# A change to a kernel

A Trainium2 kernel in raw Bass. Each change is traced through the code before it is run; then its result is given, and at the end why.

## The inputs

From the reference program:

~~~python
kernel_name = 'mk_conv_preact_d4_conv_nhwc256_a6b0e0'
~~~

The reference program's inputs, by name, type and shape:

~~~text
x: float32 [1, 64, 64, 256]
L0_conv_W1: float32 [256, 256, 1, 1]
L0_conv_W3: float32 [256, 256, 3, 3]
L0_conv_W5: float32 [256, 256, 5, 5]
L0_conv_Wdw: float32 [768, 1, 3, 3]
L0_conv_Wproj: float32 [256, 256, 1, 1]
L0_conv_temperature: float32 [8, 1, 1]
L1_conv_w1: float32 [3, 3, 256, 256]
L1_conv_b1: float32 [256]
L1_conv_w2: float32 [3, 3, 256, 256]
L1_conv_b2: float32 [256]
L2_conv_offset_w: float32 [3, 3, 256, 27]
L2_conv_offset_b: float32 [1, 1, 1, 27]
L2_conv_dcn_weight: float32 [256, 256, 3, 3]
L3_conv_mask_h: float32 [8, 64, 64]
L3_conv_mask_w: float32 [8, 64, 64]
L3_conv_Wq: float32 [256, 256]
L3_conv_bq: float32 [256]
L3_conv_Wk: float32 [256, 256]
L3_conv_bk: float32 [256]
L3_conv_Wv: float32 [256, 256]
L3_conv_bv: float32 [256]
L3_conv_Wlepe: float32 [5, 5, 1, 256]
L3_conv_blepe: float32 [256]
L3_conv_Wo: float32 [256, 256]
L3_conv_bo: float32 [256]
~~~

## The kernel

This version passes the check below. Parts that the changes do not touch are left out, as marked.

~~~python
import numpy as np
import concourse.bass as bass
from concourse import mybir
from contextlib import ExitStack
F32, F32R, F16 = mybir.dt.float32, mybir.dt.float32r, mybir.dt.float16
I32 = mybir.dt.int32
ALU = mybir.AluOpType
ACT = mybir.ActivationFunctionType
AX = mybir.AxisListType
ds = bass.ds
P = 128
SIDE = 64
PX = SIDE * SIDE
C = 256
CB = C // P
GROUP = 8
CH = 512
ROWS = CH // SIDE
NCH = PX // CH
HEADS, HD = 8, 32
HPB = P // HD
PAD5 = SIDE + 4
PAD3 = SIDE + 2
class Names:
# ... lines 25 to 28 left out
    def ps(self, name, shape, dt=F32):
        return self.stack.enter_context(self.nc.psum_tensor(f"{self.stage}_{name}", shape, dt))
# ... lines 31 to 38 left out
        self.stats = n.sb("gn_stats", [P, CB, NCH, 6])
# ... lines 40 to 44 left out
        self.scale = n.sb("gn_scale", [P, CB])
        self.shift = n.sb("gn_shift", [P, CB])
        self.step = n.sem("gn_step")
# ... lines 48 to 101 left out
VW = HD
# ... lines 103 to 110 left out
WINO_SLOTS = 4
# ... lines 112 to 127 left out
    for u, (blk, pair) in enumerate(units):
# ... lines 129 to 142 left out
        if step in ("sums", "turn"):
# ... lines 144 to 188 left out
        start, _, engine, step = min((max(clock[engine], ready(step, *q[0])), place, engine, step)
                                     for engine, steps in queues.items()
                                     for place, (step, q) in enumerate(steps.items()) if q)
        at = queues[engine][step].pop(0)
# ... lines 193 to 195 left out
def conv_qkv(nc, x_dram, gm_dram, wq_dram, wk_dram, wv_dram, wdw_dram, heads_dram, pick_dram, ident_dram, q_dram,
             parts_dram, vt_dram):
    with ExitStack() as stack:
# ... lines 199 to 214 left out
        vt = stage[:, :].rearrange("p (h m c) -> p h m c", h=HPB, c=VW)
        gm = n.sb("group_mean", [P, P])
        ident = n.sb("ident", [P, P])
# ... lines 218 to 271 left out
        with nc.Block() as block:
# ... lines 273 to 311 left out
            def _(pe):
                pe.wait_ge(consts, 16 * CONSTS)
                gn.tensor_join(pe, pb[:, 0, 0:CB * 2], gm[:, :])
                def piece(i, part):
                    u, h = divmod(i, 2)
                    blk, pair = units[u]
                    side = taps_x(blk)
                    ib, e = divmod(part, 2)
                    slot = (2 * u + ib) % WINO_SLOTS
# ... lines 321 to 368 left out
                def turn(j, at):
                    if j == 0:
                        pe.wait_ge(united, len(normed_halves))
                    if at != ON_TENSOR:
                        pe.wait_ge(deep, at + 1)
                    for c in range(TC):
                        if at == ON_TENSOR:
                            pe.wait_ge(m_copied, copies_of_conv + c + 1)
                        if j:
                            pe.wait_ge(v_kept, TC * (j - 1) + c + 1)
                        for t in range(TC):
                            mm = pe.transpose(pb[:, c, t * P:(t + 1) * P],
                                              work[:, at % 2, c * CH + t * P:c * CH + (t + 1) * P], ident[:, :])
                        mm.then_inc(v_turned, 1)
# ... lines 383 to 405 left out
            def _(act):
# ... lines 407 to 446 left out
                def keep_v(j, at):
# ... lines 448 to 453 left out
                    for c in range(TC):
# ... lines 455 to 457 left out
                        act.activation(vt[:, :, c * TC:(c + 1) * TC, :].rearrange("p h m c -> p m h c"),
                                       pb[:, c, :].rearrange("p (m h c) -> p m h c", h=HPB, c=HD), ACT.Identity).then_inc(v_kept, 1)
                        act.wait_ge(v_kept, k + 1)
                        act.dma_start(out[blk[1], :, :, m * (TC * VW):(m + 1) * (TC * VW)].rearrange("h p (m c) -> p h m c", c=VW),
                                      vt[:, :, c * TC:(c + 1) * TC, :]).then_inc(v_stored, 16)
                for step, *at in order:
# ... lines 464 to 466 left out
                    elif step == "out" and units[at[0] // 2][1]:
# ... lines 468 to 471 left out
                        act.activation(minus[:, i % 2, :], pm[:, i % 2, 1, :], ACT.Identity).then_inc(m_copied, 1)
# ... lines 473 to 481 left out
                    elif step == "diagonal":
# ... lines 483 to 485 left out
                        act.activation(work[:, ON_TENSOR % 2, c * CH:(c + 1) * CH], pm[:, c // 2, c % 2, :],
                                       ACT.Identity).then_inc(m_copied, 1)
# ... lines 488 to 491 left out
            def _(dve):
                count = 0
# ... lines 494 to 512 left out
                def weights(u, ib):
                    blk, pair = units[u]
# ... lines 515 to 519 left out
                    slot = (2 * u + ib) % WINO_SLOTS
                    up_, down, a = ring[:, slot, 0, 0:w], ring[:, slot, 1, 0:w], even[:, 0:w]
                    dve.wait_ge(raw_loaded, 32 * (i + 1))
                    first = up(combine(a, even[:, w:2 * w], p * p, a))
                    slot_free(dve, u)
                    if taps_x(blk) == 5:
                        odd_sum = up(combine(down, odd[:, w:2 * w], p * p, odd[:, 0:w]))
                        dve.wait_ge(own, first)
# ... lines 528 to 581 left out
                def out(i):
                    nonlocal copies, plus_read
                    u, h = divmod(i, 2)
                    blk, pair = units[u]
# ... lines 586 to 601 left out
                    if pair == 1:
                        dve.tensor_tensor(y[0], top, m, ALU.add).then_inc(m_read, 1)
# ... lines 604 to 627 left out
                def tap(at, k):
# ... lines 629 to 637 left out
                    if t == 4:
                        if kind == 0:
                            dve.wait_ge(q_loaded, 16 * (ob + 1))
                        else:
                            dve.wait_ge(own, count)
# ... lines 643 to 663 left out
                def unit_half(j, at):
                    dve.wait_ge(deep, at + 1)
                    dve.wait_ge(spread, j + 1)
                    dve.scalar_tensor_tensor(out=work[:, at % 2, :], in0=work[:, at % 2, :], scalar=UNIT_SCALE,
                                             in1=pb[:, :, :].rearrange("p c n -> p (c n)"), op0=ALU.mult,
                                             op1=ALU.mult).then_inc(united, 1)
# ... lines 670 to 703 left out
NNB = 3
# ... lines 705 to 707 left out
MT = PX // P
def attention(nc, parts_dram, vt_dram, temp_dram, o_dram, sum_dram, ahead):
    with ExitStack() as stack:
# ... lines 711 to 715 left out
        TS = 4
# ... lines 717 to 725 left out
        scale, shift = affine[:, :, 0], affine[:, :, 1]
# ... lines 727 to 738 left out
        added = n.sem("exps_added")
# ... lines 740 to 749 left out
        with nc.Block() as block:
            @block.sync
            def _(sp):
                sp.dma_start(temp[:, :], temp_dram).then_inc(temp_loaded, 16)
                def load(head, s):
                    at = head * HD
                    for i, (a, b) in enumerate(((0, 0), (0, 1), (1, 0), (1, 1))):
                        part = slice(i * HD, (i + 1) * HD)
                        sp.dma_start(qs[part, s, :], parts_dram[0, a, ds(at, HD), :]).then_inc(loaded[s], 16)
                        sp.dma_start(ks[part, s, :], parts_dram[1, b, ds(at, HD), :]).then_inc(loaded[s], 16)
                    sp.dma_start(vs[s][:, :, :].rearrange("p m c -> p (m c)"),
                                 vt_dram[ds(head, 1), :, :].rearrange("h p n -> (h p) n")).then_inc(v_loaded[s], 16)
                def store(head, nb, slot):
                    sp.wait_ge(pv_free, head * NNB + (nb + 3))
                    for c in range(PARTS):
                        sp.dma_start(o_dram[nb * PARTS + c, ds(head, 1), :, :].rearrange("h c n -> (h c) n"),
                                     out[c * HD:(c + 1) * HD, slot, :]).then_inc(stored[slot], 16)
                    sp.dma_start(sum_dram[ds(head, 1), nb, :, :].rearrange("h c n -> (h c) n"),
                                 out[PARTS * HD:PARTS * HD + PARTS, slot, :]).then_inc(stored[slot], 16)
# ... lines 769 to 787 left out
            def _(pe):
# ... lines 789 to 798 left out
                def total(g, slot, i, c):
                    if c == 0:
                        pe.wait_ge(added, g * (FOURS * ADDS) + (1 + (i + 1) * ADDS))
                    pe.matmul(pv[PARTS * HD:P, slot, 0:QC], pick[:, c, :], four[:, i % TS, c, :],
                              start=i == 0 and c == 0, stop=i == FOURS - 1 and c == PARTS - 1).then_inc(totaled, 1)
                def tiles(g, s, nb, s_next, nb_next, next_loaded=None):
                    slot = (s * NNB + nb) % 2
# ... lines 806 to 826 left out
                pe.wait_ge(added, 1)
# ... lines 828 to 846 left out
            def _(act):
                rate = act.alloc_register("exp_scale")
                def exp(g, slot, mt):
                    act.activation(e[:, mt % R, :, :], sc[:, mt % 2, :, 0:QC], ACT.Exp, scale=rate,
                                   bias=cur[:, slot, 1:2]).then_inc(exped, 1)
                def body(g, slot):
                    act.reg_load(rate, scale[0:1, ds(g, 1)].bitcast(I32))
                    act.wait_ge(cur_ready, g + 1)
                    for mt in range(MT):
                        act.wait_ge(scored, g * MT + (mt + 1))
                        if not isinstance(g, int) or g * MT + mt >= R:
                            act.wait_ge(summed, g * MT + (mt + 1 - R))
                            act.wait_ge(added, g * (FOURS * ADDS) + (adds_until(mt) - R // FOUR * ADDS))
                        exp(g, slot, mt)
# ... lines 861 to 866 left out
                for mt in range(LAG - 2):
                    act.wait_ge(scored, NG * MT + mt + 1)
                    act.wait_ge(summed, NG * MT + mt + 1 - R)
                    act.wait_ge(added, NG * FOURS * ADDS + adds_until(mt) - R // FOUR * ADDS)
                    exp(NG, 0, mt)
            @block.vector
            def _(dve):
                dve.wait_ge(temp_loaded, 16)
                dve.tensor_scalar(scale, temp[:, :], 1.0 / (UNIT_SCALE * UNIT_SCALE), None, ALU.mult).then_inc(tstep, 1)
                dve.tensor_scalar(shift, temp[:, :], -1.0, None, ALU.mult).then_inc(tstep, 1)
# ... lines 877 to 879 left out
                dve.tensor_scalar(temp[:, :], shift, -1.0, SCORE_RANGE, ALU.mult, ALU.add).then_inc(tstep, 1)
# ... lines 881 to 886 left out
                dve.memset(four[:, TS - 1, :, :], 0.0).then_inc(added, 1)
                for i in range(2):
                    dve.memset(spare[:, i:i + 1], 0.0).then_inc(pv_free, 1)
                def put(g, slot):
                    dve.tensor_copy(cur[:, slot, :], affine[:, ds(g, 1), :].rearrange("p g a -> p (g a)")).then_inc(cur_ready, 1)
                def add(g, i):
                    t = four[:, i % TS, :, :]
                    at = (i * FOUR) % R
                    done = g * (FOURS * ADDS) + (1 + i * ADDS)
                    dve.wait_ge(exped, g * MT + (i * FOUR + 2))
                    if not isinstance(g, int) or g or i >= TS:
                        dve.wait_ge(totaled, g * (FOURS * PARTS) + (i - TS + 1) * PARTS + PARTS)
                    dve.tensor_tensor(t, e[:, at, :, :], e[:, at + 1, :, :], ALU.add).then_inc(added, 1)
                    for k in (2, 3):
                        dve.wait_ge(exped, g * MT + (i * FOUR + k + 1))
                        dve.wait_ge(added, done + (k - 1))
                        dve.tensor_tensor(t, t, e[:, at + k, :, :], ALU.add).then_inc(added, 1)
                def move(g, slot):
                    dve.wait_ge(totaled, g * (FOURS * PARTS) + (FOURS * PARTS + PARTS))
                    if not isinstance(g, int) or g >= 2:
                        dve.wait_ge(stored[slot], (g - slot) * (8 * STORES))
                    rows = slice(0, PARTS * HD + PARTS)
                    dve.tensor_copy(out[rows, slot, :], pv[rows, slot, 0:QC]).then_inc(pv_free, 1)
                def group(g, slot):
                    for i in range(FOURS):
                        add(g, i)
                        if i == 1:
                            move(g - 1, 1 - slot)
                            put(g + 1, 1 - slot)
# ... lines 916 to 933 left out
def project(nc, o_dram, sum_dram, w_dram, spread_dram, X, gn):
    with ExitStack() as stack:
# ... lines 936 to 945 left out
        ps = n.ps("ps", [P, 2, CB, CH])
# ... lines 947 to 952 left out
        step = n.sem("step")
        projected = n.sem("projected")
        added = n.sem("added")
# ... lines 956 to 965 left out
        with nc.Block() as block:
# ... lines 967 to 977 left out
            def _(dve):
                def add(c):
                    dve.wait_ge(projected, c + 1)
                    for ob in range(CB):
                        xs = X[:, ob, c * CH:(c + 1) * CH]
                        dve.tensor_tensor(xs, ps[:, c % 2, ob, :], xs, ALU.add).then_inc(added, 1)
                    dve.wait_ge(added, CB * (c + 1))
                    for ob in range(CB):
                        gn.chunk_stats(dve, X, ob, c)
# ... lines 987 to 995 left out
                for i, (j, b) in enumerate(units):
# ... lines 997 to 999 left out
                    dve.tensor_tensor(o[:, b, begin:end], o[:, b, begin:end], ps_i[:, i % 4, skip:QC],
                                      ALU.mult).then_inc(step, 1)
# ... lines 1002 to 1009 left out
            def _(pe):
# ... lines 1011 to 1019 left out
                for c in range(NCH):
# ... lines 1021 to 1026 left out
                    if c >= 2:
                        pe.wait_ge(added, 2 * (c - 1))
# ... lines 1029 to 1040 left out
def covariance_gate(nc, gm, eye_dram, w1_dram, b1_dram, w2_dram, b2_dram, X, gn, gn_after):
    with ExitStack() as stack:
# ... lines 1043 to 1067 left out
        at = {}
# ... lines 1069 to 1073 left out
        with nc.Block() as block:
# ... lines 1075 to 1083 left out
            def _(dve):
# ... lines 1085 to 1141 left out
                dve.tensor_scalar(new[:, 0, :], new[:, 0, :], 1.0, None, ALU.add).then_inc(new_ready, 1)
                dve.tensor_tensor(new[:, 1, :], gate, gn.shift[:, :], ALU.mult).then_inc(new_ready, 1)
# ... lines 1144 to 1147 left out
                dve.tensor_scalar(X[:, 1, :], X[:, 1, :], new[:, 0, 1:2], new[:, 1, 1:2], ALU.mult, ALU.add).then_inc(x_ready, 1)
# ... lines 1149 to 1196 left out
            def _(act):
# ... lines 1198 to 1200 left out
                for b in range(CB):
                    act.activation(xc[:, b, :].rearrange("p (y x) -> p y x", x=CROP),
                                   padded(X[:, b, :], SIDE)[:, lo:lo + CROP, lo:lo + CROP], ACT.Identity,
                                   scale=gn.scale[:, b:b + 1], bias=gn.shift[:, b:b + 1]).then_inc(crop, 1)
# ... lines 1205 to 1212 left out
TAPS = 9
TAB = SIDE + 2
TILES = PX // P
OM = 3 * TAPS
def offsets_and_table(nc, gm, ident, ow_dram, ob_dram, base_dram, table_dram, X, IDX, CW, gn, ahead):
    with ExitStack() as stack:
# ... lines 1219 to 1231 left out
        pos, floor, over = (n.sb(k, [P, 2, TILES, TAPS]) for k in ("position", "floor", "over"))
# ... lines 1233 to 1238 left out
        ps_o = n.ps("ps_o", [P, 2, CH])
        ps_t = n.ps("ps_t", [P, 2, CH])
# ... lines 1241 to 1252 left out
        turned = n.sem("turned")
        xt_ready = n.sem("xt_ready")
        kept = [n.sem(f"kept{i}") for i in range(2)]
# ... lines 1256 to 1264 left out
        with nc.Block() as block:
            @block.sync
            def _(sp):
# ... lines 1268 to 1271 left out
                with sp.Fori(0, NCH // 2) as i:
                    for u in range(2):
                        sp.wait_ge(xt_ready, i * 4 + 2 * (u + 1))
                        for q in range(4):
                            dy, dx = divmod(q, 2)
                            for r in range(2):
                                lines = corner[q, ds(i * (2 * ROWS) + (u * ROWS + r + 1 - dy), ROWS // 2, 2), 1 - dx:1 - dx + SIDE, :]
                                sp.dma_start(lines.rearrange("y x c -> x y c"),
                                             xt[r * SIDE:(r + 1) * SIDE, u, :, :]).then_inc(kept[u], 16)
                for u in range(2):
                    sp.wait_ge(kept[u], 16 * 8 * NCH // 2)
# ... lines 1283 to 1304 left out
            def _(act):
                gn.scalar_std(act)
                act.wait_ge(gn.ready, 1)
                for c in range(NCH):
                    for b in range(CB):
                        at = slice(c * CH, (c + 1) * CH)
                        act.activation(xn[:, b, at], X[:, b, at], ACT.Identity, scale=gn.scale[:, b:b + 1],
                                       bias=gn.shift[:, b:b + 1]).then_inc(normed, 1)
                        act.activation(inside(xh, b, c), padded(X[:, b, at], SIDE), ACT.Identity,
                                       scale=gn.scale[:, b:b + 1], bias=gn.shift[:, b:b + 1]).then_inc(high, 1)
                for t in range(2 * NCH):
                    act.wait_ge(turned, t + 1)
                    c, j = divmod(t, 2)
                    if c >= 2:
                        act.wait_ge(kept[c % 2], 16 * 8 * (c // 2))
                    act.activation(xt[:, c % 2, 2 * j:2 * j + 2, :].rearrange("p t c -> p (t c)"), ps_t[:, t % 2, :],
                                   ACT.Identity).then_inc(xt_ready, 1)
# ... lines 1322 to 1326 left out
            def _(pe):
# ... lines 1328 to 1330 left out
                def turn(t):
                    if t >= 2:
                        pe.wait_ge(xt_ready, t - 1)
                    for j in range(2):
                        for b in range(CB):
                            mm = pe.transpose(ps_t[:, t % 2, (j * CB + b) * P:(j * CB + b + 1) * P],
                                              xn[:, b, (2 * t + j) * P:(2 * t + j + 1) * P], ident[:, :])
                    mm.then_inc(turned, 1)
                def turn_om(c):
                    pe.wait_ge(om_ready, c + 1)
                    for t in range(4 * c, 4 * c + 4):
                        h, i = divmod(t, HB)
                        mm = pe.transpose(ps_m[:, h, i * OM:(i + 1) * OM], om[:, c % 2, (t - 4 * c) * P:(t - 4 * c + 1) * P],
                                          ident[0:OM, 0:OM])
                    mm.then_inc(om_turned, 1)
                for c in range(NCH):
# ... lines 1347 to 1349 left out
                    for b in range(CB):
                        for t in range(TAPS):
                            for w, xs in ((owh, xh), (owh, xl), (owl, xh)):
                                mm = pe.matmul(ps_o[0:OM, c % 2, :], w[:, b, t * OM:(t + 1) * OM],
                                               padded(xs[:, b, :], PAD3)[:, c * ROWS + t // 3:c * ROWS + t // 3 + ROWS, t % 3:t % 3 + SIDE],
                                               start=b == 0 and t == 0 and xs is xh and w is owh,
# ... lines 1356 to 1359 left out
                    for t in range(2 * c, 2 * c + 2):
                        turn(t)
                turn_om(NCH - 1)
            @block.vector
            def _(dve):
                gn.vector_affine(dve, ps_gn[:, :])
                dve.wait_ge(loaded, 16 * 3)
                for i, (part, src) in enumerate(((owh, ow), (owl, ow))):
                    if part is owh:
# ... lines 1369 to 1380 left out
                def positions(h):
                    t = half(h)
                    dve.wait_ge(om_turned, NCH // 2 * (h + 1))
                    dve.tensor_copy(omt[:, t, :].rearrange("p t m -> p (t m)"), ps_m[:, h, 0:HB * OM]).then_inc(omt_ready, 1)
                    dve.wait_ge(omt_ready, h + 1)
                    made(dve.tensor_tensor(pos[:, :, t, :], omt[:, t, 0:2 * TAPS].rearrange("p t (a k) -> p k t a", k=2),
                                           base[:, :, :].rearrange("p k (t a) -> p k t a", a=TAPS)[:, :, t, :], ALU.add))
                    made(dve.tensor_scalar(pos[:, :, t, :], pos[:, :, t, :], 0.0, float(SIDE + 1), ALU.max, ALU.min))
                    made(dve.tensor_copy(whole[:, :, t, :], pos[:, :, t, :]))
                    made(dve.tensor_copy(floor[:, :, t, :], whole[:, :, t, :]))
                    made(dve.tensor_tensor(over[:, :, t, :], floor[:, :, t, :], pos[:, :, t, :], ALU.is_gt))
                    made(dve.tensor_tensor(floor[:, :, t, :], floor[:, :, t, :], over[:, :, t, :], ALU.subtract))
                    V.up(dve.tensor_tensor(frac[:, 1, :, t, :], pos[:, :, t, :], floor[:, :, t, :], ALU.subtract))
                    made(dve.scalar_tensor_tensor(out=row_index[:, t, :], in0=floor[:, 0, t, :], scalar=float(TAB),
                                                  in1=floor[:, 1, t, :], op0=ALU.mult, op1=ALU.add))
                    V.up(dve.tensor_copy(IDX[:, :].rearrange("p (t a) -> p t a", a=TAPS)[:, t, :], row_index[:, t, :]))
                    made(dve.tensor_scalar(frac[:, 0, :, t, :], frac[:, 1, :, t, :], -1.0, 1.0, ALU.mult, ALU.add))
                def weights(h):
                    t = half(h)
                    dve.wait_ge(masked, h + 1)
                    for k in range(2):
                        V.up(dve.tensor_tensor(rows_w[:, k, t, :], frac[:, k, 0, t, :], mask[:, t, :], ALU.mult))
                    dve.wait_ge(V.sem, V.value)
                    for q in range(4):
                        V.up(dve.tensor_tensor(CW[:, :, q].rearrange("p (t a) -> p t a", a=TAPS)[:, t, :],
                                               rows_w[:, q // 2, t, :], frac[:, q % 2, 1, t, :], ALU.mult))
                for c in range(NCH):
                    dve.wait_ge(conv, c + 1)
                    if c >= 2:
                        dve.wait_ge(om_turned, c - 1)
                    dve.tensor_scalar(om[:, c % 2, :], ps_o[0:OM, c % 2, :], obias[:, 0:1], None,
                                      ALU.add).then_inc(om_ready, 1)
                    if c == NCH // 2:
                        positions(0)
                    if c == NCH - 2:
                        weights(0)
                positions(1)
                weights(1)
def deform(nc, ident, w, table_dram, X, IDX, CW, gn):
    with ExitStack() as stack:
        n = Names(nc, stack, "dcn")
        GT = 4
        NGR = TILES // GT
# ... lines 1424 to 1435 stand in the diff
        step = n.sem("step")
        turned = n.sem("turned")
# ... lines 1438 to 1568 stand in the diff
UNITS = SIDE // UNIT
KEY_SCALE = float(HD) ** -0.5
CENTRE = LT // 2
TAPS_ON_TENSOR = (CENTRE, 2, 7, 17, 22, CENTRE - 1, CENTRE + 1)
LOCAL_BESIDE_LINEAR = 5
def tap_area(c, t):
    dy, dx = t // 5 - 2, t % 5 - 2
    y0, y1 = max(c * ROWS, -dy), min((c + 1) * ROWS, SIDE - dy)
    x0, x1 = max(0, -dx), min(SIDE, SIDE - dx)
    return dy, dx, y0, y1, x0, x1
class LocalConv:
    def __init__(self, n, V_, L):
        self.V_, self.L = V_, L
        self.w = n.sb("w_local", [P, CB, LT])
        self.bias = n.sb("b_local", [P, CB])
        self.diag = n.sb("w_diagonal", [P, CB, len(TAPS_ON_TENSOR), P])
        self.ps = n.ps("ps_local", [P, CH])
        self.diag_ready = n.sem("local_diagonal")
        self.summed = n.sem("local_summed")
        self.begun = n.sem("local_begun")
        self.done = n.sem("local_tap")
        self.count = 0
        rest = [t for t in range(LT) if t not in TAPS_ON_TENSOR]
        self.left = [[(c, t) for i in range(0, NCH, 2) for t in rest for c in (i, i + 1)] for b in range(CB)]
    def diagonals(self, pool, ident):
        for b in range(CB):
            for i, t in enumerate(TAPS_ON_TENSOR):
                pool.tensor_scalar(self.diag[:, b, i, :], ident[:, :], self.w[:, b, t:t + 1], None,
                                   ALU.mult).then_inc(self.diag_ready, 1)
    def chunk_on_tensor(self, pe, b, c):
        k = b * NCH + c
        if k == 0:
            pe.wait_ge(self.diag_ready, CB * len(TAPS_ON_TENSOR))
        else:
            pe.wait_ge(self.begun, k)
        for i, t in enumerate(TAPS_ON_TENSOR):
            dy, dx, y0, y1, x0, x1 = tap_area(c, t)
            mm = pe.matmul(padded(self.ps[:, :], SIDE)[:, y0 - c * ROWS:y1 - c * ROWS, x0:x1], self.diag[:, b, i, :],
                           padded(self.V_[:, b, :], SIDE)[:, y0 + dy:y1 + dy, x0 + dx:x1 + dx],
                           start=i == 0, stop=i == len(TAPS_ON_TENSOR) - 1)
        mm.then_inc(self.summed, 1)
    def begin(self, act, b, c):
        act.wait_ge(self.summed, b * NCH + c + 1)
        act.activation(self.L[:, b, c * CH:(c + 1) * CH], self.ps[:, :], ACT.Identity,
                       bias=self.bias[:, b:b + 1]).then_inc(self.begun, 1)
    def steps(self, dve, b, k):
        for c, t in self.left[b][:k]:
# ... lines 1616 to 1619 left out
            if self.count > 1:
                dve.wait_ge(self.done, self.count - 1)
            dve.scalar_tensor_tensor(out=out, in0=src, scalar=self.w[:, b, t:t + 1], in1=out,
                                     op0=ALU.mult, op1=ALU.add).then_inc(self.done, 1)
            self.count += 1
# ... lines 1625 to 1627 left out
def qkv_linear(nc, gm, w_dram, b_dram, wl_dram, bl_dram, x3_dram, ident, X, Q, K, V_, local, gn, ahead):
    with ExitStack() as stack:
        n = Names(nc, stack, "lin")
        w = n.sb("w", [P, 3, CB, C])
        bias = n.sb("bias", [P, 3, CB])
        xn = n.sb("xn", [P, CB, PX])
        ps_gn = n.ps("ps_gn", [P, CB * 2])
        ps = n.ps("ps", [P, 4, CH])
# ... lines 1636 to 1646 left out
        def wait_moved(eng, i):
            if i in by_act:
                eng.wait_ge(moved_act, by_act.index(i) + 1)
            else:
                eng.wait_ge(moved, by_dve.index(i) + 1)
        with nc.Block() as block:
# ... lines 1653 to 1663 left out
            def _(pool):
                pool.wait_ge(loaded, 16 * 4)
                local.diagonals(pool, ident)
            @block.scalar
            def _(act):
                gn.scalar_std(act)
                act.wait_ge(gn.ready, 1)
                for c in range(NCH):
                    for b in range(CB):
                        act.activation(xn[:, b, c * CH:(c + 1) * CH], X[:, b, c * CH:(c + 1) * CH], ACT.Identity,
                                       scale=gn.scale[:, b:b + 1], bias=gn.shift[:, b:b + 1]).then_inc(normed, 1)
                act.wait_ge(loaded, 16 * 4)
                for i in by_act:
                    c, m, ob = work[i]
                    act.wait_ge(done, i + 1)
                    ins = act.activation((Q, K, V_)[m][:, ob, c * CH:(c + 1) * CH], ps[:, i % 4, :], ACT.Identity,
                                         bias=bias[:, m, ob:ob + 1])
                    if m == 0 and ob == 0:
# ... lines 1682 to 1684 left out
                        ins = act.activation(turned_lines(X[:, 1, :])[:, :, c * ROWS:(c + 1) * ROWS],
                                             padded(ps[:, i % 4, :], SIDE).rearrange("p y x -> p x y"), ACT.Identity,
# ... lines 1687 to 1707 left out
            def _(dve):
                gn.vector_affine(dve, ps_gn[:, :])
                dve.wait_ge(loaded, 16 * 4)
                for i in by_dve:
# ... lines 1712 to 1714 left out
                    dve.tensor_scalar(out, ps[:, i % 4, :], bias[:, m, ob:ob + 1], KEY_SCALE if m == 1 else 1.0,
                                      ALU.add, ALU.mult).then_inc(moved, 1)
# ... lines 1717 to 1720 left out
def axial_attention(nc, ident, mask, x3_dram, Q, K, V_, L, local, ahead):
    with ExitStack() as stack:
# ... lines 1723 to 1733 left out
        ps_t = n.ps("ps_t", [P, 2, CH])
        ps_v = n.ps("ps_v", [P, 2, CH])
# ... lines 1736 to 1742 left out
        turned = n.sem("turned")
# ... lines 1744 to 1748 left out
        added = n.sem("lines_added")
# ... lines 1750 to 1760 left out
        with nc.Block() as block:
# ... lines 1762 to 1768 left out
            def _(pe):
# ... lines 1770 to 1801 left out
                def turn(i):
                    pe.wait_ge(probs, i + 1)
                    if i >= 2:
                        pe.wait_ge(moved, i - 1)
                    for t in range(4):
                        mm = pe.transpose(ps_t[:, i % 2, t * P:(t + 1) * P], e[:, i % R, t * P:(t + 1) * P], ident[:, :])
                    mm.then_inc(turned, 1)
                def values(i):
# ... lines 1810 to 1812 left out
                    if j == 0:
# ... lines 1814 to 1817 left out
                        if units - rows:
                            pe.wait_ge(added, 2 * (units - rows))
                    for g in range(8):
                        for r in range(2):
                            at = group_line(u, g, r)
                            k = slice((at % 2) * SIDE, (at % 2 + 1) * SIDE)
                            slot = (at % UNIT) // 2
# ... lines 1825 to 1843 left out
            def _(act):
                def exp(i):
                    act.wait_ge(maxed, i + 1)
                    if i >= R:
                        act.wait_ge(turned, i - R + 1)
# ... lines 1849 to 1853 left out
                def move(i):
                    act.wait_ge(turned, i + 1)
                    if i >= 2:
                        act.wait_ge(product, i - 1)
                    act.activation(pt[:, i % 2, :], ps_t[:, i % 2, :], ACT.Identity).then_inc(moved, 1)
                def lines(i):
                    p, u, j = items[i]
                    act.wait_ge(product, i + 1)
                    for par in range(2):
                        dst = v1[:, :].rearrange("p (x y) -> p y x", y=SIDE)[:, u * UNIT + par:(u + 1) * UNIT:2, :]
                        act.activation(dst, ps_v[:, par, :].rearrange("p (y x) -> p y x", x=SIDE), ACT.Identity).then_inc(line, 1)
                def permute(dst, src, u):
                    act.activation(turned_lines(dst)[:, u * UNIT:(u + 1) * UNIT, :],
                                   padded(src, SIDE).rearrange("p y x -> p x y")[:, u * UNIT:(u + 1) * UNIT, :],
                                   ACT.Identity).then_inc(permuted, 1)
# ... lines 1869 to 1883 left out
                for p in range(len(passes)):
# ... lines 1885 to 1888 left out
                    for g in range(TILES // 4):
                        act.wait_ge(v_turned, p * (TILES // 4) + g + 1)
                        act.activation(turned_v[:, 4 * g:4 * g + 4, :].rearrange("p t c -> p (t c)"), ps_t[:, g % 2, :],
                                       ACT.Identity).then_inc(v_moved, 1)
# ... lines 1893 to 1905 left out
            def _(dve):
                def first(i):
# ... lines 1908 to 1913 left out
                    dve.tensor_tensor(sv, ps_s[:, i % SS, :].rearrange("p (g k) -> p g k", k=SIDE),
                                      mask[:, d, b * HPB + j, :].unsqueeze(1).to_broadcast([P, 8, SIDE]),
                                      ALU.add).then_inc(masked, 1)
# ... lines 1917 to 1919 left out
                def second(i):
# ... lines 1921 to 1925 left out
                    dve.tensor_tensor(ev, ev, sm[:, i % R, :].unsqueeze(2).to_broadcast([P, 8, SIDE]),
                                      ALU.mult).then_inc(probs, 1)
                def add_lines(i):
# ... lines 1929 to 1931 left out
                    dve.wait_ge(local.done, local.count)
                    dve.wait_ge(product, i + 1)
                    for par in range(2):
                        dst = L[:, b, :].rearrange("p (y x) -> p x y", x=SIDE)[:, u * UNIT + par:(u + 1) * UNIT:2, :]
                        dve.tensor_tensor(dst, ps_v[:, par, :].rearrange("p (x y) -> p x y", y=SIDE), dst, ALU.add).then_inc(added, 1)
                    dve.wait_ge(added, 2 * (b * UNITS + u + 1))
# ... lines 1938 to 1957 left out
def output(nc, w, bias, out_dram, L, x, y):
    with ExitStack() as stack:
        n = Names(nc, stack, "out")
        ps = n.ps("ps", [P, 4, CH])
# ... lines 1962 to 1965 left out
        with nc.Block() as block:
# ... lines 1967 to 1983 left out
            def _(dve):
                for i, (c, ob) in enumerate(work):
                    dve.wait_ge(done, i + 1)
                    at = slice(c * CH, (c + 1) * CH)
                    dve.scalar_tensor_tensor(out=y[:, ob, at], in0=ps[:, i % 4, :], scalar=bias[:, ob:ob + 1],
                                             in1=x[:, ob, at], op0=ALU.add, op1=ALU.add).then_inc(ready, 1)
def conv_preact_kernel(nc, ins, out):
    q0 = nc.dram_tensor("q_before_depthwise", (CB, P, PX), F32, kind="Internal").ap()
    parts = nc.dram_tensor("unit_parts", (2, 2, C, PX), F16, kind="Internal").ap()
    vt = nc.dram_tensor("v_turned", (HEADS, P, MT * VW), F32, kind="Internal").ap()
# ... lines 1994 to 1999 left out
    with ExitStack() as stack:
        n = Names(nc, stack, "image")
        X = n.sb("x", [P, CB, PX])
        gm = n.sb("group_mean", [P, P])
        ident = n.sb("identity", [P, P])
# ... lines 2005 to 2011 left out
        with ExitStack() as inner:
            n = Names(nc, inner, "corners")
            IDX = n.sb("index", [P, TILES * TAPS], I32)
            CW = n.sb("weight", [P, TILES * TAPS, 4])
# ... lines 2016 to 2033 left out
def _laid_out(a):
# ... lines 2035 to 2042 left out
    tile, part, tap = np.meshgrid(np.arange(TILES), np.arange(P), np.arange(TAPS))
# ... lines 2044 to 2090 left out
~~~

## The check

Each version is built for the chip and then run in the instruction-level simulator with its race detector on. The run must end, and the outputs must be finite and agree with the reference within bounds. A version can fail by a data race, a semaphore race, a deadlock, NaN or inf, wrong values, a read of memory that it has not written, or a refusal by the build. The simulator fills memory that was never written with NaN and refuses most reads of bytes that still belong to an earlier tile.

## Change 1, to the kernel above

~~~diff
--- before.py
+++ after.py
@@ -1424,12 +1424,14 @@
         GS = 15
         BATCH = 3
         VS = 6
-        TS = 3
-        BEHIND = 3
+        BANKS = 2
+        BEHIND = 2
+        PAIRS_IN_GROUP = GT * TAPS // 2
         g = n.sb("gathered", [P, GS, 4 * C])
         val = n.sb("val", [P, VS, C])
         vt = n.sb("val_turned", [P, 2, TAPS, CB, GT * P])
-        ps_t = n.ps("ps_t", [P, TS, 2 * CB, P])
+        ps_v = n.ps("ps_v", [P, BANKS, 2, C])
+        ps_t = n.ps("ps_t", [P, BANKS, 2, CB, P])
         ps_o = n.ps("ps_o", [P, 2, CB, CH])
         got = [n.sem(f"gathered{i}") for i in range(GS // BATCH)]
         first = n.sem("first_product")
@@ -1438,131 +1440,131 @@
         kept = n.sem("turned_moved")
         product = n.sem("product")
         added = n.sem("added")
-        def groups(body):
-            for gr in range(NGR):
-                body(gr, gr % 2)
-        def interpolated(count):
-            return 3 * count + (2 if count % 2 else 0)
+        STEPS = 6
+        def wait_gathered(eng, m):
+            eng.wait_ge(got[m % GS // BATCH], (m // GS + 1) * BATCH * 16)
         with nc.Block() as block:
             @block.gpsimd
             def _(pool):
                 for m in range(TILES * TAPS):
                     if m % BATCH == 0 and m >= GS:
-                        pool.wait_ge(step, interpolated(m - GS + BATCH))
+                        pool.wait_ge(step, STEPS * ((m - GS + BATCH + 1) // 2))
                     pool.indirect_dma_start(g[:, m % GS, :], None, table_dram,
                                             bass.IndirectOffsetOnAxis(ap=IDX[:, m:m + 1], axis=0)).then_inc(
                                                 got[m % GS // BATCH], 16)
-            def wait_gathered(eng, m):
-                eng.wait_ge(got[m % GS // BATCH], (m // GS + 1) * BATCH * 16)
             @block.scalar
             def _(act):
-                def pair(t2, gt, gslot):
-                    for u in range(2):
-                        for k in range(TAPS):
-                            i = u * TAPS + k
-                            m = t2 * (2 * TAPS) + i
-                            wait_gathered(act, m)
-                            if m >= VS:
-                                act.wait_ge(turned, m - (VS - 1))
-                            act.activation(val[:, i % VS, :], g[:, m % GS, 0:C], ACT.Identity,
-                                           scale=CW[:, m:m + 1, 0]).then_inc(first, 1)
-                            if i >= BEHIND:
-                                move(t2, i - BEHIND, gt, gslot)
-                    for i in range(2 * TAPS - BEHIND, 2 * TAPS):
-                        move(t2, i, gt, gslot)
-                def move(t2, i, gt, gslot):
-                    u, k = divmod(i, TAPS)
-                    act.wait_ge(turned, t2 * (2 * TAPS) + (i + 1))
-                    at = (gt + u) * P
-                    act.activation(vt[:, gslot, k, :, at:at + P], ps_t[:, i % TS, 0:CB, :], ACT.Identity).then_inc(kept, 1)
-                def group(gr, slot):
-                    if gr >= 2:
+                def first_products(p):
+                    if p >= BANKS:
+                        act.wait_ge(step, STEPS * (p - BANKS + 1))
+                    for h in range(2):
+                        m = 2 * p + h
+                        wait_gathered(act, m)
+                        act.activation(ps_v[:, p % BANKS, h, :], g[:, m % GS, 0:C], ACT.Identity,
+                                       scale=CW[:, m:m + 1, 0]).then_inc(first, 1)
+                def move(p):
+                    gr, at = divmod(2 * p, GT * TAPS)
+                    (gt, k), (gt2, k2) = divmod(at, TAPS), divmod(at + 1, TAPS)
+                    if at == 0 and gr >= 2:
                         act.wait_ge(product, gr - 1)
-                    for h in range(GT // 2):
-                        pair(gr * (GT // 2) + h, 2 * h, slot)
-                groups(group)
+                    act.wait_ge(turned, p + 1)
+                    if gt == gt2:
+                        act.activation(vt[:, gr % 2, k:k + 2, :, gt * P:(gt + 1) * P], ps_t[:, p % BANKS, :, :, :],
+                                       ACT.Identity).then_inc(kept, 1)
+                    else:
+                        act.activation(vt[:, gr % 2, k, :, gt * P:(gt + 1) * P], ps_t[:, p % BANKS, 0, :, :], ACT.Identity)
+                        act.activation(vt[:, gr % 2, k2, :, gt2 * P:(gt2 + 1) * P], ps_t[:, p % BANKS, 1, :, :],
+                                       ACT.Identity).then_inc(kept, 1)
+                for p in range(NGR * PAIRS_IN_GROUP):
+                    first_products(p)
+                    if p >= BEHIND:
+                        move(p - BEHIND)
+                for p in range(NGR * PAIRS_IN_GROUP - BEHIND, NGR * PAIRS_IN_GROUP):
+                    move(p)
             @block.vector
             def _(dve):
                 waiting = [(b, c) for c in range(NCH - 2) for b in range(CB)]
                 def stats(b, c):
                     dve.wait_ge(added, CB * (c + 1))
                     gn.chunk_stats(dve, X, b, c)
-                def pair(t2):
-                    for i in range(0, 2 * TAPS, 2):
-                        if waiting and i % 4 == 2 and waiting[0][1] + 2 <= t2 // (GT // 2) >= NGR - 2:
-                            stats(*waiting.pop(0))
-                        m = t2 * (2 * TAPS) + i
-                        for q in range(1, 4):
-                            for k in range(2):
-                                if q == 1:
-                                    dve.wait_ge(first, m + (k + 1))
-                                else:
-                                    dve.wait_ge(step, m * 3 + (2 * q - 3 + k))
-                                v = val[:, (i + k) % VS, :]
-                                dve.scalar_tensor_tensor(out=v, in0=g[:, (m + k) % GS, q * C:(q + 1) * C],
-                                                         scalar=CW[:, m + k:m + k + 1, q], in1=v,
-                                                         op0=ALU.mult, op1=ALU.add).then_inc(step, 1)
-                def add(gr, slot):
+                def interpolate(p):
+                    for q in range(1, 4):
+                        for h in range(2):
+                            m = 2 * p + h
+                            if q == 1:
+                                dve.wait_ge(first, 2 * p + 2)
+                            else:
+                                dve.wait_ge(step, p * STEPS + 2 * q - 3 + h)
+                            if q == 3 and m >= VS and h == 0:
+                                dve.wait_ge(turned, p + 1 - VS // 2)
+                            v = ps_v[:, p % BANKS, h, :]
+                            dve.scalar_tensor_tensor(out=val[:, m % VS, :] if q == 3 else v,
+                                                     in0=g[:, m % GS, q * C:(q + 1) * C], scalar=CW[:, m:m + 1, q], in1=v,
+                                                     op0=ALU.mult, op1=ALU.add).then_inc(step, 1)
+                def add(gr):
                     for ob in range(CB):
                         dve.wait_ge(product, gr + 1)
                         xs = X[:, ob, gr * CH:(gr + 1) * CH]
-                        dve.tensor_tensor(xs, ps_o[:, slot, ob, :], xs, ALU.add).then_inc(added, 1)
-                def group(gr, slot):
-                    for h in range(GT // 2):
-                        t2 = gr * (GT // 2) + h
-                        pair(t2)
+                        dve.tensor_tensor(xs, ps_o[:, gr % 2, ob, :], xs, ALU.add).then_inc(added, 1)
+                for gr in range(NGR):
+                    for at in range(PAIRS_IN_GROUP):
+                        if waiting and gr >= NGR - 2 and at % 2 == 1 and waiting[0][1] + 2 <= gr:
+                            stats(*waiting.pop(0))
+                        interpolate(gr * PAIRS_IN_GROUP + at)
                     if gr:
-                        add(gr - 1, 1 - slot)
-                groups(group)
+                        add(gr - 1)
                 for b, c in waiting + [(b, NCH - 2) for b in range(CB)]:
                     stats(b, c)
-                add(NGR - 1, 1)
+                add(NGR - 1)
                 for b in range(CB):
                     stats(b, NCH - 1)
                 gn.channel_moments(dve)
                 gn.vector_moments(dve)
             @block.tensor
             def _(pe):
-                def turn(gr, gt, k):
-                    i = (gt % 2) * TAPS + k
-                    m = gr * (GT * TAPS) + (gt * TAPS + k)
-                    pe.wait_ge(step, interpolated(m + 1))
-                    if m >= TS:
-                        pe.wait_ge(kept, m - (TS - 1))
-                    for b in range(CB):
-                        mm = pe.transpose(ps_t[:, i % TS, b, :], val[:, i % VS, b * P:(b + 1) * P], ident[:, :])
+                def turn(p):
+                    pe.wait_ge(step, STEPS * (p + 1))
+                    if p >= BANKS:
+                        pe.wait_ge(kept, p + 1 - BANKS)
+                    for h in range(2):
+                        for b in range(CB):
+                            mm = pe.transpose(ps_t[:, p % BANKS, h, b, :], val[:, (2 * p + h) % VS, b * P:(b + 1) * P],
+                                              ident[:, :])
                     mm.then_inc(turned, 1)
-                def product_part(gr, slot, part, k):
+                def product_part(gr, i):
+                    part, k = divmod(i, TAPS)
                     ob, b = divmod(part, CB)
-                    if part == 0 and k == 0:
-                        pe.wait_ge(kept, (gr + 1) * (GT * TAPS))
+                    if i == 0:
+                        pe.wait_ge(kept, (gr + 1) * PAIRS_IN_GROUP)
                         if gr >= 2:
                             pe.wait_ge(added, (gr - 1) * CB)
-                    mm = pe.matmul(ps_o[:, slot, ob, :], w[:, b, k, ob * P:(ob + 1) * P], vt[:, slot, k, b, :],
+                    mm = pe.matmul(ps_o[:, gr % 2, ob, :], w[:, b, k, ob * P:(ob + 1) * P], vt[:, gr % 2, k, b, :],
                                    start=b == 0 and k == 0, stop=b == CB - 1 and k == TAPS - 1)
-                    if part == GT - 1 and k == TAPS - 1:
+                    if i == GT * TAPS - 1:
                         mm.then_inc(product, 1)
                 def last_products(gt):
-                    pe.wait_ge(kept, ((NGR - 1) * GT + gt + 1) * TAPS)
+                    pe.wait_ge(kept, (NGR - 1) * PAIRS_IN_GROUP + ((gt + 1) * TAPS + 1) // 2)
                     if gt == 0:
                         pe.wait_ge(added, (NGR - 2) * CB)
                     at = slice(gt * P, (gt + 1) * P)
                     for ob in range(CB):
                         for b in range(CB):
                             for k in range(TAPS):
-                                mm = pe.matmul(ps_o[:, 1, ob, at], w[:, b, k, ob * P:(ob + 1) * P], vt[:, 1, k, b, at],
+                                mm = pe.matmul(ps_o[:, (NGR - 1) % 2, ob, at], w[:, b, k, ob * P:(ob + 1) * P],
+                                               vt[:, (NGR - 1) % 2, k, b, at],
                                                start=b == 0 and k == 0, stop=b == CB - 1 and k == TAPS - 1)
                     if gt == GT - 1:
                         mm.then_inc(product, 1)
-                def group(gr, slot):
-                    for gt in range(GT):
-                        for k in range(TAPS):
-                            turn(gr, gt, k)
-                            if gr:
-                                product_part(gr - 1, 1 - slot, gt, k)
-                            if gr == NGR - 1 and gt and k == BEHIND + 1:
+                for gr in range(NGR):
+                    for at in range(PAIRS_IN_GROUP):
+                        turn(gr * PAIRS_IN_GROUP + at)
+                        if gr:
+                            for i in range(2 * at, 2 * at + 2):
+                                product_part(gr - 1, i)
+                        if gr == NGR - 1:
+                            gt, over = divmod(2 * at - 2 * BEHIND - 2, TAPS)
+                            if gt >= 1 and over < 2:
                                 last_products(gt - 1)
-                groups(group)
                 last_products(GT - 1)
 LT = 25
 UNIT = 16
~~~

### Trace

**Step 1. Inventory, in the diff's order.**
- Constants: `TS` goes. `BANKS = 2`, `BEHIND = 2` and `PAIRS_IN_GROUP` = 4*9//2 = 18 come in. NGR = 32//4 = 8, so there are 144 pairs and 288 tiles.
- PSUM: `ps_v` [P,2,2,256] is new, `ps_t` becomes [P,2,2,2,128], `ps_o` is unchanged.
- `interpolated` and `groups` go; `STEPS = 6` counts `step` per pair.
- Pool: the reuse wait for slots of `g` is restated in pairs.
- ACT: `first_products` writes `ps_v`; `move` copies a pair from `ps_t` to `vt`; `kept` counts pairs.
- DVE: `interpolate` works in `ps_v` and writes `val` at q == 3; `stats` and `add` are re-indexed.
- PE: `turn(p)`, `product_part(gr, i)`, `last_products(gt)` and its trigger.

**Step 2. Does PSUM hold it?** `ps_v` is 2*2*256*4 = 4096 B, two banks. `ps_t` is 2*2*2*128*4 = 4096 B, two banks. `ps_o` is 8192 B, four banks. The sum is 16384 B, exactly the partition. Is another PSUM tensor live? In `project`, also run with X live, `ps` [P,2,CB,CH] takes four banks, and `ps_i` has four slots whose size is not printed. The body of the calling function between lines 2005 and 2033 is left out, and no printed line puts a PSUM tensor around `deform`. `LocalConv` owns one bank, but its constructor call is not printed. Each slot of `ps_v` and `ps_t` is 2048 B, so each slot is one bank if the layout starts at a bank edge.

**Step 3. Operands.** `act.activation(ps_v[...])` writes F32 to PSUM, which is legal. In `scalar_tensor_tensor`, in0 = g is SBUF, in1 = v is PSUM and the scalar is SBUF: one PSUM tensor input, within the Trainium skill's PSUM limit for VectorE. The output is F32 PSUM for q = 1, 2 and SBUF for q = 3. In `move`, both sides are [P,2,2,128], with k at most 7 where `gt == gt2`. The transposes are 128x128 F32 into F32.

**Step 4. ps_v, ACT against DVE.** Can the two meet in one bank?
- p = 0, 1: ACT writes banks 0 and 1 with no wait. DVE starts p = 0 after `first` >= 2, when both halves are written, so ACT no longer writes bank 0.
- p = 2: ACT waits `step` >= 6*1, so pair 0 is done, including its q = 3 reads.
- p = 143: it waits 6*142, so pair 141 is done.

DVE on p needs `first` >= 2p+2. The banks alternate strictly.

**Step 5. The DVE chain inside a pair.** Increments run q1h0 (6p+1), q1h1 (6p+2), q2h0 (+3), q2h1 (+4), q3h0 (+5), q3h1 (+6). The wait `p * STEPS + 2 * q - 3 + h` gives 6p+1 for q2h0, 6p+2 for q2h1, 6p+3 for q3h0 and 6p+4 for q3h1. Each is the number of its own producer.

**Step 6. val slots.** Pair p uses slots (2p)%6 and (2p+1)%6, last used by pair p-3. At p = 3, m = 6, so `turned` >= 1 is asked, which is pair 0. At p = 143 it is 141, pair 140. The h = 1 write follows the same wait in queue order. PE reads after `step` >= 6(p+1), with both halves written.

**Step 7. Gather slots.** At m = 15, tiles 0..2 must be free; the wait is 6*(4//2) = 12, pairs 0 and 1, tiles 0..3. At m = 18 tiles 3..5 must be free: 6*(7//2) = 18, tiles 0..5. At m = 285 it is 6*137, tiles 0..273, and 270..272 are needed. ACT's reads of those slots precede `first`, which precedes `step`. DVE has no wait on `got`, but `first` >= 2p+2 follows ACT's waits for both tiles. The semaphore value (m//15+1)*48 is the full count of all three DMAs, and the next round is issued only after ACT has passed it. No partial count is read.

**Step 8. ps_t.** `turn(p)` waits `kept` >= p-1, so move(p-2) is done; `move(p)` waits `turned` >= p+1. Four transposes share one bank, but nothing accumulates, and the last one signals; the TensorE page states that matmuls complete in program order.

The straddling case is the suspicious one. At at = 8, taps are (0,8) and (1,0), and the first of two activations has no increment. Is `kept` proof of both? Both read the same bank, and PE rewrites it at turn(p+2). The Trainium skill's PSUM page calls the ScalarE queue strict FIFO, with updates fired on completion; the second activation comes last in that queue. That is queue order rather than an explicit statement of completion order, so some doubt about the race detector remains. No ACT data passes between the two, so no same-engine read depends on it.

**Step 9. vt and products.** Move at at == 0 of gr = 2 waits `product` >= 1, group 0, the last reader of slot 0. At gr = 7 it waits 6, group 5, slot 1. `product_part(gr, 0)` waits 18(gr+1), all pairs. Thirty-six parts are spread two per turn over 18 turns, so i = 35 falls at at = 17 and increments. `ps_o` reuse: group 2 waits `added` >= 2, which is add(0), same slot.

**Step 10. last_products.** The trigger is divmod(2at-6, 9). at = 8 gives 10, (1,1), part 0; at = 12 gives 18, (2,0), part 1; at = 17 gives 28, (3,1), part 2; other values have over >= 2 or gt < 1. at = 0 gives gt = -1. Part 3 follows the loop. The thresholds above 126 are 5, 9, 14, 18, covering taps 0..9, 0..17, 0..27, 0..35, against 9, 18, 27, 36 needed. `added` >= 12 is add(5), the last reader of `ps_o[1]`. Each start clears bits for a bank whose earlier columns are finished, so nothing is lost. `product` reaches 7 at at = 17, then 8.

**Step 11. Can it stall?** At gr, PE stops after turn(18gr) for `kept` >= 18gr. ACT reaches move(18gr-1) after first_products(18gr+1), which needs `step` >= 6*18gr; DVE has that, since its turned wait at 18gr-1 is for 18gr-3. At at = 8 of gr 7, turns through 134 are issued and `kept` 131 needs only move(130), after first_products(132), which needs 6*131. At at = 17, 140 is asked with turns through 143. DVE's add(gr-1) waits `product` gr, which PE reaches after turn(18gr+17); that needs `kept` 18gr+16 and a pair already interpolated. ACT's product wait at move(18gr) is met by parts issued before turn(18gr). No cycle is found.

**Step 12. Statistics.** At gr = 6, nine odd positions pop chunks up to 4; the largest needs `added` >= 10, and add(4) came after group 5. At gr = 7 the remaining three pop, chunk 5 with `added` 12. Chunk 6 follows add(6), chunk 7 follows add(7). All 16 are covered in the same order.

**Step 13. Weighing.** Every reuse count agrees by hand. The riskiest new access is the ACT/DVE sharing of `ps_v`, closed by `act.wait_ge(step, STEPS * (p - BANKS + 1))` and `dve.wait_ge(first, 2 * p + 2)`. The remaining doubts are the full PSUM and the unsignalled activation. The forecast is a pass.

Verdict before the run: it passes the check (chance of passing: 86 in 100).

### Result

The version passed the check. It also gave the right result on a Trainium2 chip.

## Why change 1 passed

A near version failed with a data race:

~~~text
PsumBankConflict: PSUM bank conflict (core 0): DVE READ(dcn_ps_v) and the earlier Activation WRITE(dcn_ps_v) both use PSUM bank 0, partitions 0-31, and nothing orders them: the earlier instruction is Activation instruction #973 and engine DVE is only synchronized with Activation instructions through #972.
Prior Instruction I-10293 : ACT Activation wait:S[dcn_gathered0]>=48 out=[dt.float32@dcn_ps_v_set+256:[[1024, 128], [1, 256]]] in=[dt.float32@dcn_gathered_set+1024:[[15360, 128], [1, 256]], 0, dt.float32@corners_weight_set+4:[[1152, 128], [4, 1]], 0] func=ActivationFunctionType.Identity  update:S[dcn_first_product]++1
[cut]
~~~

From that version to this one:

~~~diff
--- before.py
+++ after.py
@@ -1493,5 +1493,5 @@
                             m = 2 * p + h
                             if q == 1:
-                                dve.wait_ge(first, m + 1)
+                                dve.wait_ge(first, 2 * p + 2)
                             else:
                                 dve.wait_ge(step, p * STEPS + 2 * q - 3 + h)
~~~

The place easiest to break is `ps_v[:, p % BANKS, h, :]`. One half is C = 256 fp32 values, 1024 B, so both halves of a pair share one 2 KiB bank. ACT fills them with two activations, and DVE then reads and rewrites them in place. Distinct columns do not separate the engines. The PSUM page of the Trainium skill says that two engines on one bank and quadrant collide whatever the address, and the message applies the same rule.

`dve.wait_ge(first, 2 * p + 2)` keeps DVE out until both of ACT's writes are complete. In the other direction, `act.wait_ge(step, STEPS * (p - BANKS + 1))` keeps ACT out until all six DVE steps of pair p - 2 are done.

The near version waits `first` >= m + 1. For pair 0, h = 0, that is 1, so only the first activation is covered. The message names Activation instruction #973, writing `dcn_ps_v_set+256`, with DVE synchronized only through #972. Its inputs, `gathered_set+1024` and `corners_weight_set+4`, identify tile m = 1, the h = 1 half. The DVE READ is likely the h = 0 step of pair 0; its own instruction is cut from the message.

The PE side holds too: `turn(p)` waits for `kept` p + 1 - BANKS, and `move(p)` waits for `turned` p + 1.

The trace in hindsight. The forecast was right. Step 4 decided it, with "DVE on p needs `first` >= 2p+2" and both halves written before DVE enters the bank. One phrase there is false: "ACT writes banks 0 and 1 with no wait". `wait_gathered(act, m)` precedes every activation into `ps_v`, and the near version's message prints `dcn_gathered0]>=48` on one. What pairs 0 and 1 lack is a wait on `step`. The remaining numbers recount correctly.

The pass settles two doubts for this check: the PSUM fit of step 2, which partly rested on left-out lines, and the straddling pair in step 8, whose first activation has no increment. The given chip result also came out right with both in place.

To carry over. When a change moves an intermediate into PSUM and packs two halves into one bank, check that the other engine's first wait covers the writes to both halves, not only the half it reads, and check the reuse wait the same way.
